# Cross-network kernel: scratch space of the bias-weight product preamble and the gating of the first input loads

A Trainium2 kernel in raw Bass, reviewed for correctness before it was run.

## The reference

~~~python
import numpy as np
import jax
import jax.numpy as jnp
def _softmax(x, axis=-1):
    return jax.nn.softmax(x, axis=axis)
def _gelu(x):
    return jax.nn.gelu(x, approximate=True)
def _silu(x):
    return jax.nn.silu(x)
def _sigmoid(x):
    return jax.nn.sigmoid(x)
def _layernorm(x, axis=-1, eps=1e-5):
    m = jnp.mean(x, axis=axis, keepdims=True)
    v = jnp.var(x, axis=axis, keepdims=True)
    return (x - m) / jnp.sqrt(v + eps)
def _scatter_add(tgt, idx, src, axis=0):
    return tgt.at[idx].add(src)
def _segment_sum(src, seg, n):
    return jax.ops.segment_sum(src, seg, n)
kernel_name = 'mk_rec_standalone_d1_rec_5a872a'
def setup_inputs(seed: int = 0):
    np.random.seed(seed)
    _w = jnp.asarray
    def _rec_inputs():
        import jax
        import jax.numpy as jnp
        _rk = jax.random.key(seed)
        r_inputs = -7.10856e-05 + 0.999911 * jax.random.normal(jax.random.fold_in(_rk, 1), (16384, 4096), jnp.float32)
        return r_inputs
    r_inputs = _rec_inputs()
    def _L0_rec_setup():
        import jax, jax.numpy as jnp
        import numpy as np
        B, D, L = (16384, 4096, 6)
        key = jax.random.key(seed)
        k_x, k_w = jax.random.split(key)
        inputs = jax.random.normal(k_x, (B, D), dtype=jnp.float32)
        bound = float(np.sqrt(6.0 / (D + 1)))
        w = jax.random.uniform(k_w, (L, D, 1), dtype=jnp.float32, minval=-bound, maxval=bound)
        b = jnp.zeros((L, D), dtype=jnp.float32)
        return {'inputs': inputs, 'w': w, 'b': b}
    _L0_rec_all = _L0_rec_setup()
    _L0_rec_in = {k: v for k, v in _L0_rec_all.items() if k in ('w', 'b', )}
    del _L0_rec_all
    return {
        "r_inputs": r_inputs,
        "L0_rec_w": _L0_rec_in["w"],
        "L0_rec_b": _L0_rec_in["b"],
    }
def reference(r_inputs, L0_rec_w, L0_rec_b):
    import jax
    import jax.numpy as jnp
    def _L0_rec_ref(inputs, w, b):
        import jax, jax.numpy as jnp
        import numpy as np
        B, D, L = (16384, 4096, 6)
        x0 = inputs
        def step(x, wb):
            wi, bi = wb
            xw = jnp.matmul(x, wi)
            x_new = x0 * xw + bi + x
            return (x_new, None)
        x, _ = jax.lax.scan(step, inputs, (w, b))
        return x
    y = _L0_rec_ref(r_inputs, L0_rec_w, L0_rec_b)
    return y
_drawn_inputs = setup_inputs
def setup_inputs(seed=0):
    import zlib
    import numpy as np
    out = dict(_drawn_inputs(seed))
    spreads = {'L0_rec_b': (0.0, 0.1)}
    factors = {}
    for name, (base, spread) in spreads.items():
        noise = np.random.default_rng([zlib.crc32(name.encode()), seed]).standard_normal(out[name].shape)
        drawn = base * np.exp(spread * noise) if base else spread * noise
        out[name] = jnp.asarray(drawn.astype(out[name].dtype))
    for name, factor in factors.items():
        out[name] = (out[name] * factor).astype(out[name].dtype)
    return out
~~~

## The kernel before

This version passed the check below.

~~~python
from contextlib import ExitStack
import concourse.bass as bass
from concourse import mybir
F32 = mybir.dt.float32
ALU = mybir.AluOpType
ACT = mybir.ActivationFunctionType
P = 128
Q = 32
G = P // Q
TB = 2
BR = 4
KM = 2
NCHUNK = 4
LP = 8
BANK = 512
HALF_BANKS = 4
def cross_network(nc, x, w, b, out):
    rows, D = x.shape
    L = w.shape[0]
    n_tiles = rows // P
    n_batches = n_tiles // TB
    n_slots = BR * TB
    n_rounds = n_batches // BR
    CH = D // NCHUNK
    KB = CH // Q
    HALF = HALF_BANKS * BANK
    n_halves = D // HALF
    assert L <= LP and G * LP == Q and n_tiles % n_slots == 0 and D % HALF == 0 and CH % (Q * G) == 0
    w_rows = w.rearrange("l d a -> l (d a)")
    with ExitStack() as ctx:
        def sb(name, shape):
            return ctx.enter_context(nc.sbuf_tensor(name, shape, F32))
        def ps(name, shape):
            return ctx.enter_context(nc.psum_tensor(name, shape, F32))
        def sem(name):
            return ctx.enter_context(nc.semaphore(name))
        tiles = sb("tiles", [P, n_slots, D])
        blocks = sb("blocks", [P, NCHUNK, TB, CH])
        weights = sb("weights", [P, D // Q, Q])
        c_last = sb("c_last", [P, D])
        ones = sb("ones", [P, P])
        earlier = sb("earlier", [L, LP])
        ident = sb("ident", [L, LP])
        group_mask = sb("group_mask", [P, G])
        lanes = sb("lanes", [P, P // LP])
        layer_sel = sb("layer_sel", [P, KM, LP])
        cw_part = sb("cw_part", [L, n_halves])
        cw_sum = sb("cw_sum", [L, 1])
        cw_diag = sb("cw_diag", [L, LP])
        cw = sb("cw", [P, LP])
        spread = sb("spread", [P, TB, KM, G, Q])
        growth = sb("growth", [P, TB, LP])
        scale = sb("scale", [P, 2, TB, LP])
        w_stage = tiles[:, n_slots - 1, :]
        b_stage = tiles[0:L, n_slots - 2, :]
        cw_prod = tiles[0:L, n_slots - 3, :]
        dots = ps("dots", [P, TB, KM, Q])
        turned = ps("turned", [P, TB, LP])
        scratch = ps("scratch", [P, HALF])
        x_landed = [sem(f"x_landed{s}") for s in range(n_slots)]
        y_stored = [sem(f"y_stored{s}") for s in range(n_slots)]
        w_landed = [sem(f"w_landed{g}") for g in range(G)]
        b_landed = sem("b_landed")
        stage_zeroed = sem("stage_zeroed")
        ones_ready = sem("ones_ready")
        zeros_ready = sem("zeros_ready")
        masks_built = sem("masks_built")
        weights_ready = sem("weights_ready")
        group_mask_ready = sem("group_mask_ready")
        scratch_filled = sem("scratch_filled")
        products_summed = sem("products_summed")
        cw_summed = sem("cw_summed")
        cw_diag_ready = sem("cw_diag_ready")
        scratch_copied = sem("scratch_copied")
        blocks_ready = sem("blocks_ready")
        blocks_used = sem("blocks_used")
        dots_spread = sem("dots_spread")
        turned_ready = sem("turned_ready")
        growth_ready = sem("growth_ready")
        scale_ready = sem("scale_ready")
        tiles_done = sem("tiles_done")
        block = ctx.enter_context(nc.Block())
        @block.sync
        def _(sp):
            sp.dma_start(b_stage, b).then_inc(b_landed, 16)
            sp.dma_start(tiles[:, 0, :], x[0:P, :]).then_inc(x_landed[0], 16)
            sp.wait_ge(stage_zeroed, 2)
            for g in range(G):
                at = g * Q + g * LP
                sp.dma_start(w_stage[at:at + L, :], w_rows).then_inc(w_landed[g], 16)
            for s in range(1, n_slots):
                if s == n_slots - 3:
                    sp.wait_ge(products_summed, n_halves)
                    sp.wait_ge(weights_ready, 1)
                sp.dma_start(tiles[:, s, :], x[s * P:(s + 1) * P, :]).then_inc(x_landed[s], 16)
            with sp.Fori(1, n_rounds) as r:
                for s in range(n_slots):
                    sp.wait_ge(y_stored[s], r * 16)
                    sp.dma_start(tiles[:, s, :], x[bass.ds((r * n_slots + s) * P, P), :]).then_inc(x_landed[s], 16)
        @block.gpsimd
        def _(pool):
            nc.gpsimd.memset(w_stage[:, 0:D // 2], 0.0).then_inc(stage_zeroed, 1)
            nc.gpsimd.memset(layer_sel[:], 0.0).then_inc(zeros_ready, 1)
            nc.gpsimd.memset(ident[:], 0.0).then_inc(zeros_ready, 1)
            pool.wait_ge(ones_ready, 1)
            nc.gpsimd.affine_select(out=earlier[:], in_=ones[0:L, 0:LP], compare_op=ALU.is_ge, fill=0.0,
                                    base=-1, pattern=[[1, LP]], channel_multiplier=-1).then_inc(masks_built, 1)
            pool.wait_ge(zeros_ready, 2)
            nc.gpsimd.affine_select(out=ident[:], in_=ident[:], compare_op=ALU.not_equal, fill=1.0,
                                    base=0, pattern=[[-1, LP]], channel_multiplier=1).then_inc(masks_built, 1)
            for q in range(P // LP):
                m = q // G % KM
                nc.gpsimd.affine_select(out=layer_sel[:, m, :], in_=layer_sel[:, m, :],
                                        compare_op=ALU.not_equal, fill=1.0,
                                        base=-q * LP, pattern=[[-1, LP]],
                                        channel_multiplier=1).then_inc(masks_built, 1)
                pool.wait_ge(masks_built, 3 + q)
            nc.gpsimd.affine_select(out=lanes[:], in_=ones[:, 0:P // LP], compare_op=ALU.is_ge, fill=0.0,
                                    base=0, pattern=[[-LP, P // LP]],
                                    channel_multiplier=1).then_inc(masks_built, 1)
            pool.wait_ge(masks_built, 3 + P // LP)
            nc.gpsimd.affine_select(out=lanes[:], in_=lanes[:], compare_op=ALU.is_ge, fill=0.0,
                                    base=LP - 1, pattern=[[LP, P // LP]],
                                    channel_multiplier=-1).then_inc(masks_built, 1)
        @block.scalar
        def _(act):
            for h in range(n_halves):
                act.wait_ge(scratch_filled, h + 1)
                nc.scalar.copy(c_last[:, h * HALF:(h + 1) * HALF], scratch[:]).then_inc(scratch_copied, 1)
            act.wait_ge(scratch_filled, 2 * n_halves + 1)
            nc.scalar.copy(cw[:], scratch[:, 0:LP]).then_inc(scratch_copied, 1)
            def make_growth(batch, first=False):
                act.wait_ge(blocks_used, (batch + 1) * NCHUNK)
                if first:
                    act.wait_ge(group_mask_ready, 1)
                for g in range(G):
                    nc.scalar.activation(spread[:, :, :, g, :], dots[:], ACT.Copy,
                                         scale=group_mask[:, g:g + 1]).then_inc(dots_spread, 1)
                act.wait_ge(turned_ready, batch + 1)
                if not first:
                    act.wait_ge(scale_ready, batch * TB)
                nc.scalar.activation(growth[:], turned[:], ACT.Identity,
                                     bias=ones[:, 0:1]).then_inc(growth_ready, 1)
            def store(batch, round_, q):
                for t in range(TB):
                    s = q * TB + t
                    act.wait_ge(tiles_done, batch * TB + t + 1)
                    act.dma_start(out[bass.ds((round_ * n_slots + s) * P, P), :],
                                  tiles[:, s, :]).then_inc(y_stored[s], 16)
            make_growth(0, first=True)
            for q in range(1, BR):
                store(q - 1, 0, q - 1)
                make_growth(q)
            with act.Fori(1, n_rounds) as r:
                store(r * BR - 1, r - 1, BR - 1)
                make_growth(r * BR)
                for q in range(1, BR):
                    store(r * BR + q - 1, r, q - 1)
                    make_growth(r * BR + q)
            store(n_batches - 1, n_rounds - 1, BR - 1)
            for s in range(n_slots):
                act.wait_ge(y_stored[s], 16 * n_rounds)
        @block.vector
        def _(dve):
            nc.vector.memset(w_stage[:, D // 2:D], 0.0).then_inc(stage_zeroed, 1)
            nc.vector.memset(ones[:], 1.0).then_inc(ones_ready, 1)
            for g in range(G):
                dve.wait_ge(w_landed[g], 16)
            dve.wait_ge(stage_zeroed, 2)
            nc.vector.transpose(weights[:].rearrange("p k q -> p (k q)"), w_stage).then_inc(weights_ready, 1)
            for t in range(TB):
                dve.wait_ge(x_landed[t], 16)
                for c in range(NCHUNK):
                    last = nc.vector.transpose(blocks[:, c, t, :], tiles[:, t, c * CH:(c + 1) * CH])
                    if t == TB - 1:
                        last.then_inc(blocks_ready, 1)
            for h in range(n_halves):
                dve.wait_ge(scratch_filled, n_halves + h + 1)
                at = slice(h * HALF, (h + 1) * HALF)
                nc.vector.tensor_tensor_reduce(out=cw_prod[:, at], in0=scratch[0:L, :], in1=w_stage[0:L, at],
                                               scale=1.0, scalar=0.0, op0=ALU.mult, op1=ALU.add,
                                               accum_out=cw_part[:, h:h + 1]).then_inc(products_summed, 1)
            dve.wait_ge(products_summed, n_halves)
            nc.vector.reduce_sum(cw_sum[:], cw_part[:], mybir.AxisListType.X).then_inc(cw_summed, 1)
            dve.wait_ge(cw_summed, 1)
            dve.wait_ge(masks_built, 4 + P // LP)
            nc.vector.tensor_scalar(cw_diag[:], ident[:], cw_sum[:, 0:1], None, ALU.mult).then_inc(cw_diag_ready, 1)
            nc.vector.reduce_sum(group_mask[:], lanes[:].rearrange("p (i g) -> p g i", g=G),
                                 mybir.AxisListType.X).then_inc(group_mask_ready, 1)
            def transpose_chunk(batch, q, c):
                nc.vector.transpose(blocks[:, c, :, :].rearrange("p t n -> p (t n)"),
                                    tiles[:, q * TB:(q + 1) * TB, c * CH:(c + 1) * CH]
                                    ).then_inc(blocks_ready, 1)
            def scan(batch, q):
                dve.wait_ge(growth_ready, batch + 1)
                for t in range(TB):
                    nc.vector.tensor_tensor_scan(scale[:, q % 2, t, 0:L], growth[:, t, 0:L], cw[:, 0:L],
                                                 1.0, ALU.mult, ALU.add).then_inc(scale_ready, 1)
            def finish(batch, q, t):
                s = q * TB + t
                dve.wait_ge(scale_ready, batch * TB + t + 1)
                nc.vector.scalar_tensor_tensor(out=tiles[:, s, :], in0=tiles[:, s, :],
                                               scalar=scale[:, q % 2, t, L - 1:L], in1=c_last[:],
                                               op0=ALU.mult, op1=ALU.add).then_inc(tiles_done, 1)
            def transpose_and_finish(batch, q, landed):
                for s in range(q * TB, (q + 1) * TB):
                    dve.wait_ge(x_landed[s], landed)
                for c in range(NCHUNK):
                    dve.wait_ge(blocks_used, (batch - 1) * NCHUNK + c + 1)
                    transpose_chunk(batch, q, c)
                    if c == 1:
                        scan(batch - 1, (q - 1) % BR)
                    if c % 2 == 1:
                        finish(batch - 1, (q - 1) % BR, c // 2)
            dve.wait_ge(scratch_copied, n_halves + 1)
            for q in range(1, BR):
                transpose_and_finish(q, q, 16)
            with dve.Fori(1, n_rounds) as r:
                for q in range(BR):
                    transpose_and_finish(r * BR + q, q, r * 16 + 16)
            scan(n_batches - 1, BR - 1)
            for t in range(TB):
                finish(n_batches - 1, BR - 1, t)
        @block.tensor
        def _(pe):
            pe.wait_ge(b_landed, 16)
            pe.wait_ge(ones_ready, 1)
            pe.wait_ge(masks_built, 2)
            for h in range(2 * n_halves):
                if 1 <= h <= n_halves:
                    pe.wait_ge(scratch_copied, h)
                if h > n_halves:
                    pe.wait_ge(products_summed, h - n_halves)
                for c in range(HALF_BANKS):
                    at = (h % n_halves) * HALF + c * BANK
                    into = scratch[:, c * BANK:(c + 1) * BANK]
                    if h >= n_halves:
                        last = nc.tensor.matmul(into[0:L, :], earlier[:, 0:L], b_stage[:, at:at + BANK],
                                                start=True, stop=True)
                    else:
                        last = nc.tensor.matmul(into, ones[0:L, :], b_stage[:, at:at + BANK],
                                                start=True, stop=True)
                last.then_inc(scratch_filled, 1)
            pe.wait_ge(cw_diag_ready, 1)
            nc.tensor.matmul(scratch[:, 0:LP], ones[0:L, :], cw_diag[:], start=True,
                             stop=True).then_inc(scratch_filled, 1)
            pe.wait_ge(weights_ready, 1)
            parts = G // KM
            def batch_dots(batch, first=False):
                if not first:
                    pe.wait_ge(dots_spread, batch * G)
                for c in range(NCHUNK):
                    pe.wait_ge(blocks_ready, batch * NCHUNK + c + 1)
                    for k in range(0, KB, KM):
                        i = k // KM % parts
                        at = i * KM * Q
                        last = nc.tensor.matmul(dots[at:at + KM * Q, :, :, :],
                                                weights[:, c * KB + k:c * KB + k + KM, :],
                                                blocks[:, c, :, k * Q:(k + KM) * Q],
                                                start=(c == 0 and k < parts * KM),
                                                stop=(c == NCHUNK - 1 and k >= KB - parts * KM),
                                                tile_position=(0, at))
                    last.then_inc(blocks_used, 1)
                pe.wait_ge(dots_spread, batch * G + G)
                if not first:
                    pe.wait_ge(growth_ready, batch)
                else:
                    pe.wait_ge(masks_built, 4 + P // LP)
                for t in range(TB):
                    for m in range(KM):
                        last = nc.tensor.matmul(turned[:, t, :], spread[:, t, m, :, :], layer_sel[:, m, :],
                                                start=(m == 0), stop=(m == KM - 1))
                last.then_inc(turned_ready, 1)
            batch_dots(0, first=True)
            with pe.Fori(1, n_batches) as n:
                batch_dots(n)
_INS = ["r_inputs", "L0_rec_w", "L0_rec_b"]
def kernel(**inputs):
    import numpy as _np
    import concourse.bacc as _bacc
    from concourse import mybir as _mybir
    from concourse.bass_utils import run_bass_kernel_spmd as _run
    nc = _bacc.Bacc("TRN2", target_bir_lowering=False, num_devices=1)
    arrays, args = {}, []
    for name in _INS:
        a = _np.ascontiguousarray(inputs[name])
        arrays[f"in_{name}_dram"] = a
        args.append(nc.dram_tensor(f"in_{name}_dram", a.shape, _mybir.dt.from_np(a.dtype), kind="ExternalInput").ap())
    shape = tuple(arrays["in_r_inputs_dram"].shape)
    out = nc.dram_tensor("out_0_dram", shape, _mybir.dt.float32, kind="ExternalOutput").ap()
    cross_network(nc, *args, out)
    r = _run(nc, [arrays], core_ids=[0])
    return r.results[0]["out_0_dram"]
~~~

## The change

The preamble forms, for each layer, the dot product of the accumulated earlier biases with that layer's weights, and needs somewhere to put the elementwise products that are only wanted for their sum. This version writes those products over the staged weight rows, which are already transposed into `weights` by then, and gives up the separate scratch view in tile slot 5. With slot 5 free, the sync engine can issue one more input load before it waits for the preamble. Only slots 6 and 7, which still stage the biases and the weights, stay behind the wait.

~~~diff
--- before.py
+++ after.py
@@ -52,9 +52,8 @@
         growth = sb("growth", [P, TB, LP])
         scale = sb("scale", [P, 2, TB, LP])
         w_stage = tiles[:, n_slots - 1, :]
         b_stage = tiles[0:L, n_slots - 2, :]
-        cw_prod = tiles[0:L, n_slots - 3, :]
         dots = ps("dots", [P, TB, KM, Q])
         turned = ps("turned", [P, TB, LP])
         scratch = ps("scratch", [P, HALF])
         x_landed = [sem(f"x_landed{s}") for s in range(n_slots)]
@@ -88,9 +87,9 @@
             for g in range(G):
                 at = g * Q + g * LP
                 sp.dma_start(w_stage[at:at + L, :], w_rows).then_inc(w_landed[g], 16)
             for s in range(1, n_slots):
-                if s == n_slots - 3:
+                if s == n_slots - 2:
                     sp.wait_ge(products_summed, n_halves)
                     sp.wait_ge(weights_ready, 1)
                 sp.dma_start(tiles[:, s, :], x[s * P:(s + 1) * P, :]).then_inc(x_landed[s], 16)
             with sp.Fori(1, n_rounds) as r:
@@ -176,9 +175,9 @@
                         last.then_inc(blocks_ready, 1)
             for h in range(n_halves):
                 dve.wait_ge(scratch_filled, n_halves + h + 1)
                 at = slice(h * HALF, (h + 1) * HALF)
-                nc.vector.tensor_tensor_reduce(out=cw_prod[:, at], in0=scratch[0:L, :], in1=w_stage[0:L, at],
+                nc.vector.tensor_tensor_reduce(out=w_stage[0:L, at], in0=scratch[0:L, :], in1=w_stage[0:L, at],
                                                scale=1.0, scalar=0.0, op0=ALU.mult, op1=ALU.add,
                                                accum_out=cw_part[:, h:h + 1]).then_inc(products_summed, 1)
             dve.wait_ge(products_summed, n_halves)
             nc.vector.reduce_sum(cw_sum[:], cw_part[:], mybir.AxisListType.X).then_inc(cw_summed, 1)
~~~

## The check

The check is the build for the chip, then a run in the instruction-level simulator with its race detector on. The run must end, and the outputs must be finite and agree with the reference within bounds. The ways it can end:

A. it passes
B. a data race: two accesses to the same memory (SBUF, PSUM or DRAM) that nothing orders, a PSUM bank conflict among them
C. a semaphore race: a wait that different increments can meet, or an increment or clear that is not ordered with a wait and can change what the wait sees
D. deadlock or hang: instructions wait on each other for ever, whether the build finds the cycle, the simulator stops, or the run times out
E. NaN or inf turns up in an output or on the way
F. wrong values: finite, but they differ from the reference by more than the check allows
G. a read of memory that was never written or still holds another tile's data, or an access out of bounds
H. the build refuses the kernel: no space, an operand or instruction that the hardware rules do not allow, or a check of the builder such as low-precision accumulation
I. the chip stops the program with an error

## The review, before the run

Sizes: D=4096, L=6, n_slots=8, HALF=2048, n_halves=2, G=4. `w_stage` is slot 7 and `b_stage` is slot 6. `cw_prod` was slot 5 and is gone.

**Slot 5 load.** The sync engine now issues s=1..5 without a preamble wait. Nothing else touches slot 5 before its `x_landed[5]`, because the only former writer was the removed `cw_prod`. Safe.

**Slot 6 load over `b_stage`.** The readers are the PE matmuls for h=0..3. Before s=6 the sync engine runs `sp.wait_ge(products_summed, n_halves)`. The second product waits for `scratch_filled` 4, which the last bias matmul sets. All PE reads of `b_stage` are therefore finished. Safe.

**Slot 7 load over `w_stage`.** It must follow the transpose's read and the reduces' reads and new writes. `weights_ready` 1 covers the first. `products_summed` 2 covers the others, since the increment sits on the writing instruction. Both waits precede s=6, hence s=7. Safe.

**Weight DMAs and zeroing against the new write.** DVE passes all four `w_landed[g]` at 16 and `stage_zeroed` at 2 before the transpose, so every earlier write to `w_stage` is ordered before the reduces. Group 0 puts the layers in rows 0..5, the rows that are read and now overwritten.

**In-place operation.** `out=w_stage[0:L, at]` and `in1=w_stage[0:L, at]` are the same access pattern, elementwise, with no shifted overlap. `in0` is in PSUM, so there is only one PSUM input, and the SBUF operands start at partition 0. `tensor_tensor_reduce` has two tensor sources, so the split-half port mode does not apply. The kernel already does `out=tiles[:, s, :], in0=tiles[:, s, :]` in `finish`. h=0 touches columns 0..2047 and h=1 columns 2048..4095, so h=1 still reads original weights. `accum_out` goes to separate columns of `cw_part`.

**Least trusted place: the transpose of `w_stage` against the reduce's write.** `nc.vector.transpose(weights..., w_stage)` reads rows 0..5, and the first reduce later overwrites them. Both are on DVE, and DVE never waits for `weights_ready`. The reduce waits for `scratch_filled` 3, but the chain behind it is PE, `scratch_copied`, ACT, the bias DMA, Pool's first two `masks_built` and DVE's own `ones_ready`, which is raised before the transpose. PE waits for `weights_ready` only after these matmuls, so no semaphore path joins the two accesses; queue order alone does.

This is a write after a read. The Trainium skill's PSUM page gives the Vector queue as strict FIFO, and its VectorE page describes a drain before the next op starts. The measured same-engine hazard there is a read after a write. Eight block transposes and two `x_landed` waits also lie between the two instructions. The earlier operation likely consumes its input before the later one can write, so the values in `weights` are likely right. What remains is whether the race detector demands a semaphore even for this order. The existing same-engine waits (`products_summed`, `cw_summed`, `scale_ready`, the Pool mask waits) all guard reads of fresh writes, so the passing code neither confirms nor excludes that.

**Counts and deadlock.** `products_summed` reaches 2 from DVE alone; its waits are PE 1 at h=3, sync 2 and DVE 2. The products need `b_landed`, slots 0 and 1, and the weight DMAs, all issued before the new wait position, so there is no cycle. The trip counts of the main loops are untouched, and s=6 and s=7 still increment `x_landed` once each.

**Later uses of `w_stage`.** The reduces are its last readers and the main loop uses `weights`, so the overwritten rows are never needed again.

**Space and numerics.** `cw_prod` was a view, so SBUF size does not change. The sum uses the same operands and order, all fp32. PSUM use is identical.

Chances: A 0.63, B 0.30, C 0.01, D 0.01, E 0.005, F 0.02, G 0.005, H 0.015, I 0.005.

Forecast: A

## The result

The version failed with a data race.

~~~text
RaceCondition: Single-core race (core 0)
WRITE(tiles) without proper synchronization with prior op READ(tiles) which is DVE instruction #3, but this WRITE is only synchronized with DVE instructions through #2.
Prior Instruction I-477 : DVE StreamTranspose wait:S[stage_zeroed]>=2 out=[dt.float32@weights_set:[[4096, 128], [1, 4096]]] in=[dt.float32@tiles_set+28672:[[32768, 128], [1, 4096]]]  update:S[weights_ready]++1
Current Instruction I-489 : DVE TENSOR_TENSOR_REDUCE wait:S[scratch_filled]>=3 out=[dt.float32@tiles_set+28672:[[32768, 6], [1, 2048]], dt.float32@cw_part_set:[[2, 6], [1, 1]]] in=[dt.float32@scratch_set:[[2048, 6], [1, 2048]], dt.float32@tiles_set+28672:[[32768, 6], [1, 2048]], 0, 1] isa_opcode=174 verify=True op_name=TENSOR_TENSOR_REDUCE rd1_en=True subdim=0 shape=CustomDveShape.TTSS imm2=0.0 row=1 perf_max=0 stateful=False 
~~~

## The repair

A later version passed the same check. Against the failing version:

~~~diff
--- before.py
+++ after.py
@@ -173,6 +173,7 @@
                     last = nc.vector.transpose(blocks[:, c, t, :], tiles[:, t, c * CH:(c + 1) * CH])
                     if t == TB - 1:
                         last.then_inc(blocks_ready, 1)
+            dve.wait_ge(weights_ready, 1)
             for h in range(n_halves):
                 dve.wait_ge(scratch_filled, n_halves + h + 1)
                 at = slice(h * HALF, (h + 1) * HALF)
~~~

## Why

The change makes `w_stage` both input and output of the reduce: `nc.vector.tensor_tensor_reduce(out=w_stage[0:L, at], ...)`. Earlier on the same engine, `nc.vector.transpose(weights[:].rearrange("p k q -> p (k q)"), w_stage)` reads the whole of slot 7. In the version before, the reduce only read `w_stage` and wrote its products to `cw_prod` in slot 5. The transpose and the reduce then shared bytes only as two readers, which need no order. The edit turns the second access into a write, so a write after a read appears on one engine, and no wait was added for it.

The message names this pair. The offset `tiles_set+28672` is 7 × 4096, which is slot 7. The write covers 6 partitions and 2048 columns, the first half. The wait `scratch_filled` >= 3 belongs to h=0, because the wait is for n_halves + h + 1 = 3.

The DVE numbers can be counted in the code. The memset of `w_stage[:, D // 2:D]` is #1, the memset of `ones` is #2, and the transpose is #3, which updates `weights_ready`. The message says the reduce is synchronized with DVE only through #2.

That matches the wait chain. The third increment of `scratch_filled` comes from the PE matmuls of h=2. Before its first matmul PE waits for `pe.wait_ge(ones_ready, 1)`, which DVE #2 raises. PE then waits for `scratch_copied`, raised by ACT, whose copies depend only on earlier `scratch_filled` values. PE's `pe.wait_ge(weights_ready, 1)` stands after all these matmuls, and the sync engine's wait on that semaphore guards its DMAs alone. The `x_landed` waits that DVE passes before the reduce are those of slots 0 and 1, whose loads do not depend on the transpose. Nothing the reduce had waited for therefore proved that #3 had completed.

By the same chain the second reduce looks ordered. The matmuls of h=3 wait for `products_summed` 1, which the first reduce raises after the transpose. This rests on the detector counting a later DVE completion as covering earlier ones, as its word "through" suggests.

The repair is one line before the loop, `dve.wait_ge(weights_ready, 1)`. The transpose raises `weights_ready` on completion, so no reduce can start until its read of slot 7 is over. The line is a real ordering of the two accesses and not just a silencing of the check. It cannot deadlock, because the increment comes from an earlier instruction on the same engine. It leaves the semaphore's count unchanged, so the PE and sync waits on it are unaffected.

The other edits are unrelated to the race: the removal of `cw_prod` and the move of the sync wait from `n_slots - 3` to `n_slots - 2`. They are still in the version that passed. The in-place form of the reduce itself also passed.

The evidence does not settle whether the missing wait ever changed a value. The race report is all that is shown of the failing run, and no output comparison from it is shown.

## On a chip

Harm on a chip is unlikely but not excluded. The Trainium skill's PSUM page gives the Vector queue as strict FIFO, and by the code eight block transposes run between the read and the write. The same-engine hazard its VectorE page reports as measured is a read after a write, so no measurement shown covers this order.

## The review in hindsight

The review found the exact pair and the exact gap: "no semaphore path joins the two accesses; queue order alone does". It gave B 0.30 and still forecast A. It kept the detector's demand open ("What remains is whether the race detector demands a semaphore even for this order") and then put the larger chance on queue order being enough. The detector in this check did not accept queue order for this pair, whatever the values.

It also set the passing code aside: "the passing code neither confirms nor excludes that". Its ground was that the existing same-engine waits "all guard reads of fresh writes". Both statements hold as written, but they leave out `finish`, which overwrites tiles that DVE's own `transpose_chunk` read. There a semaphore path does exist: `blocks_ready` to PE, `blocks_used` to ACT, then `growth_ready` back to DVE. `scan` on `scale` is similar: its overwrite comes after `growth_ready`, which ACT raises only after waiting for `tiles_done` from the previous `finish`. The same-engine overwrites in the main loop thus come with a completion path. That does not prove the detector needs one, but with the new write being the exception, B deserved the larger chance.

## What to carry to other kernels

When an edit sends a result into a buffer that used to be read-only at that point, list every earlier reader, those on the writing engine included, and name the semaphore that proves each one complete. In raw code under this race detector, queue order between two DVE instructions did not order a write after a read. If the reader already raises a semaphore on completion, check whether the writer waits for it, at a count that cannot be met without this reader's own increment; here the one-line repair was such a wait.
